# A change to a kernel

A Trainium2 kernel in raw Bass. Each change is traced through the code before it is run; then its result is given, and at the end why.

## The inputs

From the reference program:

~~~python
kernel_name = 'mk_adaln_ffn_d2_seqx_r8_31f2a5'
~~~

The reference program's inputs, by name, type and shape:

~~~text
x: float32 [4, 256, 256]
fside_BxSxS_0: float32 [4, 256, 256]
cond_512: float32 [4, 64]
L0_cond_w: float32 [256]
L0_cond_u: float32 [256]
L0_ffn_ln_w: float32 [256]
L0_ffn_ff_ln_w: float32 [256]
L0_ffn_wq: float32 [256, 2048]
L0_ffn_wk: float32 [256, 512]
L0_ffn_wv: float32 [256, 512]
L0_ffn_wo: float32 [2048, 256]
L0_ffn_gate_w: float32 [256, 8]
L0_ffn_w1: float32 [8, 256, 896]
L0_ffn_w3: float32 [8, 256, 896]
L0_ffn_w2: float32 [8, 896, 256]
L1_cond_w: float32 [256]
L1_cond_u: float32 [256]
L1_ffn_w_gate: float32 [704, 256]
L1_ffn_w_up: float32 [704, 256]
L1_ffn_w_down: float32 [256, 704]
L1_ffn_up_reorder_index: int32 [256]
L1_ffn_down_reorder_index: int32 [704]
~~~

## The kernel

This version passes the check below. Parts that the changes do not touch are left out, as marked.

~~~python
import numpy as np
import concourse.bass as bass
from concourse import mybir
from contextlib import ExitStack
F32 = mybir.dt.float32
F16 = mybir.dt.float16
BF16 = mybir.dt.bfloat16
I32 = mybir.dt.int32
U32 = mybir.dt.uint32
ALU = mybir.AluOpType
ACT = mybir.ActivationFunctionType
AX = mybir.AxisListType
P = 128
B, S, D = 4, 256, 256
TT = S // P
NT = B * TT
C = D // P
H, KVH, HD = 16, 4, 128
NE, FF = 8, 896
FC = FF // P
FA, FB = 4 * P, FF - 4 * P
MT = 2 * B * S // P + NE - 1
# ... lines 23 to 25 left out
INTER = 704
# ... lines 27 to 29 left out
WS = 64.0
# ... lines 31 to 35 left out
ROUND = 8
# ... lines 37 to 42 left out
def constants():
# ... lines 44 to 47 left out
    rope = np.stack([np.concatenate([cos, cos]), np.concatenate([-sin, sin])], 1) / WS
    diag = np.where(np.arange(P)[None, :] > np.arange(P)[:, None], -1e38, 0.0)
    mask = np.concatenate([diag, np.zeros((P, P)), diag], 1)
    before = (np.arange(P)[:, None] < np.arange(P)[None, :]).astype(np.float32)
    iota = np.tile(np.arange(NE, dtype=np.float32), (P, 1))
    tiles = np.tile(np.arange(MT, dtype=np.float32), (P, 1))
    lane = np.tile(np.arange(P, dtype=np.float32), (P, 1))
# ... lines 55 to 61 stand in the diff
            return ctx.enter_context(nc.sbuf_tensor(name, shape, dt))
        def sem(name):
            return ctx.enter_context(nc.semaphore(name))
# ... lines 65 to 67 left out
        CN = P + BLK + P + P + NE + MT + P + NT + 2 * S
        con = sb("con", [P, CN])
        ident = con[:, 0:P]
        mask = con[:, P:P + BLK]
        before = con[:, P + BLK:2 * P + BLK]
# ... lines 73 to 97 left out
        oT = cut(areg, 10240, 8192, F16).rearrange("p (s h n) -> p s h n", s=2, h=H)
# ... lines 99 to 107 left out
        cond_buf = (recurrence_buffers(10240), recurrence_buffers(6912))
# ... lines 109 to 111 left out
        eh = cut(areg, 1024, FF)
# ... lines 113 to 126 left out
        gate, gsig, tval, tscaled, tgrid, gprod0, gprod1 = (cut(areg, 8832 + k * INTER, INTER) for k in range(7))
        upv0, upv1 = (cut(breg, 2048 + k * INTER, INTER) for k in range(2))
        gprods, upvs = (gprod0, gprod1), (upv0, upv1)
        x0 = sb("x0", [P, NT, D])
# ... lines 131 to 133 left out
        wln = sb("wln", [P, C])
        ffln = sb("ffln", [P, D])
        wu = sb("wu", [P, 4, C])
        cond = sb("cond", [P, B, 64])
# ... lines 138 to 159 left out
        pb = [ctx.enter_context(nc.psum_tensor(f"pb{i}", [P, 512], F32)) for i in range(2)]
        sc2 = ctx.enter_context(nc.psum_tensor("sc2", [P, 2, 512], F32))
        pt2 = ctx.enter_context(nc.psum_tensor("pt2", [P, 2, 512], F32))
        po = ctx.enter_context(nc.psum_tensor("po", [P, 512], F32))
        pw = ctx.enter_context(nc.psum_tensor("pw", [P, 512], F32))
# ... lines 165 to 175 left out
        cmp = sb("cmp", [P, MT * NE])
        tmap = sb("tmap", [P, 2, MT])
        tmi = sb("tmi", [1, MT], I32)
        endi = sb("endi", [1, NE], I32)
        identb = sb("identb", [P, P], BF16)
        rs = sb("rs", [P, 10, NT])
        place = sb("place", [P, 2, 2 * NT], I32)
        placef = sb("placef", [P, 2, 2 * NT])
        row_ids = sb("row_ids", [P, MT], I32)
# ... lines 185 to 202 stand in the diff
        s_x = [sem(f"x_in{b}") for b in range(B)]
        s_w = [sem(f"w_in{k}") for k in range(RING)]
        s_xs = [sem(f"xs_in{k}") for k in range(4)]
# ... lines 206 to 211 left out
        def load_expert(eng, e):
            base = (e % RING) * WEXP
            n = C * FF
# ... lines 215 to 217 left out
                          t["L0_ffn_w3"][e].rearrange("(c p) n -> p c n", p=P)).then_inc(s_w[e % RING], 16)
            eng.dma_start(wreg[:, base + 2 * n:base + WEXP].rearrange("p (c n) -> p c n", c=FC),
# ... lines 220 to 238 stand in the diff
            for n, w in (("L0_ffn_wq", H * HD), ("L0_ffn_wk", KVH * HD), ("L0_ffn_wv", KVH * HD)):
                sp.dma_start(stage[:, :, at:at + w], t[n].rearrange("(c p) n -> p c n", p=P)).then_inc(s["qkv_in"], 16)
                at += w
            sp.wait_ge(s["qkvhi_done"], 1)
            sp.wait_ge(s["qkvlo_done"], 2)
            sp.dma_start(stage_wo, t["L0_ffn_wo"].rearrange("(h p) n -> p h n", p=P)).then_inc(s["wo_in"], 16)
            sp.wait_ge(s["wolo_done"], 4)
            load_expert(sp, 0)
            for i in range(NT):
                sp.wait_ge(s["h2_ready"], i + 1)
                sp.dma_start(h2_dram[i * P:(i + 1) * P, :], h2[:, i, :]).then_inc(s["h2_out"], 16)
            sp.wait_ge(s["wo_done"], NT)
            load_expert(sp, 1)
            load_expert(sp, 2)
            sp.wait_ge(s["tmap_ready"], 1)
            for e in range(NE):
                if e >= RING:
                    last = sp.value_load(endi[0:1, e - RING:e - RING + 1], min_val=1, max_val=MT + 1)
                    sp.wait_ge(s["down_done"], last)
                    load_expert(sp, e)
                sp.wait_ge(s_w[e % RING], 48 * (e // RING + 1))
                sp.sem_inc(s["w_ready"], 1)
            for i in range(NT):
                sp.wait_ge(s["yo_ready"], i + 1)
# ... lines 263 to 268 stand in the diff
                if beside and u < 4:
                    beside(u)
# ... lines 271 to 279 left out
        def expert_steps(eng, step, ratio_piece, weight_piece, down_piece):
# ... lines 281 to 290 left out
            first = 2 * ROUND + 1
            step(first, 1)
            step(first + 1, 0)
            for k in range(2):
                step(first + 2 + k, 1 - k, [bound(down_piece, k, h) for h in range(2)])
            for n in range(first + 4, MT + 1):
                step(n, n % 2)
        def within(u, lag):
# ... lines 299 to 305 stand in the diff
                    pe.wait_ge(s["fT_copied"], b - 1)
                for c in range(C):
                    for i in range(TT):
                        last = nc.tensor.transpose(pb[b % 2][:, c * S + i * P:c * S + (i + 1) * P],
                                                   f_tok[:, b, i, c * P:(c + 1) * P], ident)
# ... lines 311 to 334 left out
            def split_products(bank, w, m, first=True, final=True):
                order = ((0, 0), (0, 1), (1, 0))
                for k, (a, b) in enumerate(order):
                    last = nc.tensor.matmul(bank, w(a), m(b), start=first and k == 0, stop=final and k == 2)
                return last
            def proj(n, bank, col, pair):
                for c in range(C):
# ... lines 342 to 347 stand in the diff
            pe.wait_ge(s["qkvlo_done"], 1)
            pe.wait_ge(s["fT_copied"], B)
            for n in range(KU):
                if n >= 2:
                    pe.wait_ge(s["swap_done"], n - 1)
                proj(n, pb[n % 2], H * HD + (n % KVH) * HD, n // KVH)
                if n >= 2:
                    pe.wait_ge(s["vlo_done"], n - 1)
                for c in range(C):
                    last = split_products((po, pw)[n % 2][:, :], lambda a: hT[:, a, c, n * P:(n + 1) * P],
# ... lines 358 to 360 left out
            def scores(u, buf):
# ... lines 362 to 364 left out
                kv, pair = (u % H) // (H // KVH), u // H
# ... lines 366 to 381 left out
            def weighted_values(u, buf):
# ... lines 383 to 385 left out
                kv, pair = (u % H) // (H // KVH), u // H
# ... lines 387 to 394 left out
            def route(i):
                pe.wait_ge(s["h2_ready"], i + 1)
                if i >= 2:
                    pe.wait_ge(s["h2T_copied"], i - 1)
                for c in range(C):
                    last = nc.tensor.transpose(pb[i % 2][:, c * P:(c + 1) * P], h2[:, i, c * P:(c + 1) * P], ident)
                last.then_inc(s["h2T_done"], 1)
                pe.wait_ge(s["h2T_copied"], i + 1)
                for c in range(C):
                    last = nc.tensor.matmul(po[:, i * NE:(i + 1) * NE], h2T[:, i % 2, c * P:(c + 1) * P], gate_w[:, c, :],
                                            start=c == 0, stop=c == C - 1)
                last.then_inc(s["gate_tile"], 1)
            def project_out(pair):
                pe.wait_ge(s["olo_done"], (pair + 1) * H)
# ... lines 409 to 423 stand in the diff
                    proj(None, pb[parity], (u % H) * HD, u // H)
                if within(u, 2):
# ... lines 426 to 436 left out
            pe.wait_ge(s["mk_ready"], 1)
            nc.tensor.matmul(po[:, 128:128 + NT * NE], before, MK, start=True, stop=True)
            nc.tensor.matmul(po[:, 256:256 + NT * NE], ones, MK, start=True, stop=True).then_inc(s["rank_done"], 1)
            for k in range(2 * NT):
                if k % NT == 0:
                    pe.wait_ge(s["hot_ready"], k // NT + 1)
                last = nc.tensor.matmul(pw[:, 0:MT], hot_place[:, k, :], hot_tile[:, k, :], start=k == 0, stop=k == 2 * NT - 1)
            last.then_inc(s["ids_done"], 1)
# ... lines 445 to 465 left out
            def x_transposes(n, k, piece=None):
                pe.wait_ge(s_xs[k], 16 * (n // 4 + 1))
                if not isinstance(n, int) or n >= 1:
                    pe.wait_ge(s["xT_copied"], n)
                if piece:
                    piece(po)
                for c in range(C):
                    last = nc.tensor.transpose(po[:, c * P:(c + 1) * P], xs[k][:, c * P:(c + 1) * P], ident)
                last.then_inc(s["xT_done"], 1)
            def up(n, parity, base, part):
                lo, w = (0, FA) if part == 0 else (FA, FB)
                for m in range(2):
                    bank = (pb[m] if part == 0 else sc2[:, m])[:, 0:w]
                    for c in range(C):
                        last = nc.tensor.matmul(bank, xsT[:, parity, c * P:(c + 1) * P],
# ... lines 481 to 487 stand in the diff
                    last = nc.tensor.transpose(pt2[:, c // 4, c % 4 * P:(c % 4 + 1) * P], hh[:, c * P:(c + 1) * P], ident)
                last.then_inc(s["hT_done"], 1)
            def down(n, parity, piece=None):
                pe.wait_ge(s["hTlo_done"], n + 1)
                pe.wait_ge(s["w2lo_done"], n + 1)
                if not isinstance(n, int) or n >= 1:
                    pe.wait_ge(s["y_copied"], n)
                if piece:
                    piece(pw)
                for c in range(FC):
                    last = split_products(pw[:, 0:D], lambda a: hhT[:, a, c, :], lambda a: w2s[parity][a][:, c, :], c == 0, c == FC - 1)
                last.then_inc(s["down_done"], 1)
            pe.wait_ge(s["tmap_ready"], 1)
            pe.wait_ge(s["identb_ready"], 1)
            pe.sem_inc(s["down_done"], 1)
# ... lines 503 to 506 left out
            def tile_step(n, parity, pieces=(None, None), place=None):
                fixed = isinstance(n, int)
                if not fixed or n < MT:
                    e, base = tile_base(n)
# ... lines 511 to 517 stand in the diff
                if not fixed or n < MT:
                    if not fixed or n + 1 < MT:
                        k = (n + 1) % 4 if fixed else (place[1] + 2) % 4
# ... lines 521 to 525 left out
            def quantised_transposes(i):
                pe.wait_ge(s["qx_ready"], i // 2 + 1)
                if i >= 1:
                    pe.wait_ge(s["qxT_copied"], i)
                else:
                    pe.wait_ge(s["xT_copied"], MT)
                for c in range(C):
                    last = nc.tensor.transpose(po[:, :].bitcast(BF16)[:, c * P:(c + 1) * P], qx[:, i // 2 % 2, i % 2, c * P:(c + 1) * P], identb[:, :])
                last.then_inc(s["qxT_done"], 1)
# ... lines 535 to 544 stand in the diff
                        for c in range(C):
                            last = nc.tensor.matmul(bank, qxT[:, c, :], q1w[:, m, c, k * IH:(k + 1) * IH],
                                                    start=c == 0, stop=c == C - 1)
                last.then_inc(s["gu_done"], 1)
            def inner_transposes(i):
                pe.wait_ge(s["qt_ready"], i + 1)
                if i >= 1:
                    pe.wait_ge(s["qtT_copied"], i)
                else:
                    pe.wait_ge(s["hTlo_done"], MT)
                for c in range(NI):
                    last = nc.tensor.transpose(pt2[0:IQ, 0, :].bitcast(BF16)[:, c * P:(c + 1) * P], qt[:, c * IQ:(c + 1) * IQ], identb[:, :])
                last.then_inc(s["qtT_done"], 1)
            def down_quantised(i):
                pe.wait_ge(s["qtT_copied"], i + 1)
                if i >= 1:
                    pe.wait_ge(s["yo_read"], i)
                else:
                    pe.wait_ge(s["y_copied"], MT)
                for c in range(NI):
                    last = nc.tensor.matmul(pw[:, 0:D], qtT[0:IQ, c, :], q1d[0:IQ, c, :], start=c == 0, stop=c == NI - 1)
                last.then_inc(s["dn_done"], 1)
# ... lines 567 to 575 left out
        def _(act):
# ... lines 577 to 580 left out
                act.wait_ge(s["act_link"], links[0])
            for b in range(B):
                act.dma_start(f_tok[:, b], tokens(t["fside_BxSxS_0"], b)).then_inc(s_f[b], 16)
# ... lines 584 to 605 stand in the diff
            for b in range(B):
                act.wait_ge(s_x[b], 16)
                nc.scalar.activation(sg[:, b, :], x_in[:, b, :], ACT.Sigmoid).then_inc(s["sg_exp"], 1)
            def split_high():
                act.wait_ge(s["qkv_in"], 48)
                for c in range(C):
                    for q in range(2):
                        nc.scalar.activation(qkv16[:, 0, c, 0:20 * HD].rearrange("p (h q i) -> p h q i", q=2, i=HD // 2)[:, :, q, :],
                                             stage[:, c, q:20 * HD:2].rearrange("p (h i) -> p h i", i=HD // 2), ACT.Copy, scale=WS)
                nc.scalar.activation(qkv16[:, 0, :, 20 * HD:], stage[:, :, 20 * HD:], ACT.Copy, scale=WS).then_inc(s["qkvhi_done"], 1)
            def squares(b):
                act.wait_ge(s["x0_ready"], b + 1)
                for i in range(TT):
                    last = nc.scalar.activation(t1[:, b % 2, i * D:(i + 1) * D], x0[:, b * TT + i, :], ACT.Square,
                                                accum_out=ssq[:, 0, b * TT + i:b * TT + i + 1])
                last.then_inc(s["ssq_ready"], 1)
            def hidden_high(b):
                act.wait_ge(s["hTp_done"], b + 1)
                for c in range(C):
# ... lines 625 to 631 stand in the diff
                    hidden_high(b - 1)
                if b + 2 < B:
                    exponentials_of_batch(b + 2, b % 2, cond_buf[0])
# ... lines 635 to 638 left out
            def swap_halves(n, parity):
                act.wait_ge(s["rope_done"], n + 1)
                if not isinstance(n, int) or n >= 2:
                    act.wait_ge(s["radd_done"], n - 1)
                nc.scalar.copy(t2[0:HH, parity, :], pb[parity][HH:HD, :])
                nc.scalar.copy(t2[HH:HD, parity, :], pb[parity][0:HH, :]).then_inc(s["swap_done"], 1)
# ... lines 645 to 654 left out
            def pT_high(u, parity):
# ... lines 656 to 658 left out
                nc.scalar.copy(pT[:, parity, 0], pt2[:, :, 0:BLK]).then_inc(s["pThi_done"], 1)
            def o_high(u):
                act.wait_ge(s["av_done"], u + 1)
                nc.scalar.copy(oT[:, 0, bass.ds(u % H, 1), :].rearrange("p a n -> p (a n)"), po[:, :]).then_inc(s["ohi_done"], 1)
            for n in range(KU):
                swap_halves(n, n % 2)
                act.wait_ge(s["v_done"], n + 1)
                nc.scalar.copy(v16[:, 0, n, :], (po, pw)[n % 2][:, :]).then_inc(s["vhi_done"], 1)
# ... lines 667 to 675 left out
            def wo_high(u):
                hs = slice(u * 4, u * 4 + 4)
                act.wait_ge(s["wo_in"], 16)
                nc.scalar.activation(wo16[:, 0, hs], stage_wo[:, hs], ACT.Copy, scale=WS).then_inc(s["wohi_done"], 1)
# ... lines 680 to 682 left out
            def squares_of_tile(i):
                act.wait_ge(s["x1a_done"], i + 1)
                nc.scalar.activation(h2[:, i, :], x0[:, i, :], ACT.Square, accum_out=ssq[:, 0, i:i + 1]).then_inc(s["ssq2_ready"], 1)
            def copy_h2T(i):
                act.wait_ge(s["h2T_done"], i + 1)
                if i >= 2:
                    act.wait_ge(s["gate_tile"], i - 1)
                nc.scalar.copy(h2T[:, i % 2, :], pb[i % 2][:, 0:D]).then_inc(s["h2T_copied"], 1)
# ... lines 691 to 695 left out
            act.wait_ge(s["d_ready"], 1)
            nc.scalar.activation(gts[:, :, 1], gts[:, :, 0], ACT.Exp).then_inc(s["ge_ready"], 1)
# ... lines 698 to 712 left out
            def copy_xT(n, parity, piece=None):
                act.wait_ge(s["xT_done"], n + 1)
                if piece:
                    piece(po)
                if not isinstance(n, int) or n >= 2:
                    act.wait_ge(s["upb_done"], n - 1)
                nc.scalar.copy(xsT[:, parity, :], po[:, 0:D]).then_inc(s["xT_copied"], 1)
            act.wait_ge(s["tmap_ready"], 1)
            act.wait_ge(s["h2_out"], 16 * NT)
            copy_xT(0, 0)
            def w2_high(n, parity):
                e = act.value_load(tmi[0:1, bass.ds(n, 1)], min_val=0, max_val=NE - 1)
                act.wait_ge(s["w_ready"], e + 1)
                if not isinstance(n, int) or n >= 2:
                    act.wait_ge(s["down_done"], n)
                nc.scalar.activation(w2s[parity][0].rearrange("p c n -> p (c n)"),
                                     wreg[:, bass.ds((e % RING) * WEXP + 2 * C * FF, FC * D)], ACT.Copy, scale=WS).then_inc(s["w2hi_done"], 1)
            for k in range(2):
                act.sem_inc(s_y[k], 16)
            def tile_step(n, parity, pieces=(None, None), place=None):
                fixed = isinstance(n, int)
                if place and place[1] in (0, 3):
                    k = place[1] // 3
                    exponentials_of_batch(place[0] * 2 + (B + k), k, cond_buf[1])
# ... lines 737 to 744 stand in the diff
                        act.wait_ge(s["down_done"], n)
                    nc.scalar.copy(hhT[:, 0, 0:4, :], pt2[:, 0, :].rearrange("p (c n) -> p c n", c=4))
                    nc.scalar.copy(hhT[:, 0, 4:FC, :], pt2[:, 1, 0:FB].rearrange("p (c n) -> p c n", c=FC - 4)).then_inc(s["hT_copied"], 1)
                if not fixed or n + 1 < MT:
                    copy_xT(n + 1, 1 - parity, pieces[0])
# ... lines 750 to 756 stand in the diff
                        pieces[1](pw)
                    act.wait_ge(s_y[1 - parity], 16 * ((n + 1) // 2))
                    nc.scalar.activation(ysb[:, 1 - parity, :], pw[:, 0:D], ACT.Copy, scale=1.0 / WS).then_inc(s["y_copied"], 1)
                    act.wait_ge(s["y_copied"], n)
                    act.dma_start(ys_dram[bass.ds((n - 1) * P, P), :], ysb[:, 1 - parity, :]).then_inc(s_y[1 - parity], 16)
            expert_steps(act, tile_step, ratio_piece, weight_piece, down_piece)
            def input_gate(p):
                act.wait_ge(s["x1_ready"], p + 1)
                if p >= 1:
                    act.wait_ge(s["qx_ready"], p)
                nc.scalar.activation(xsig, x1[:, 2 * p:2 * p + 2, :].rearrange("p i n -> p (i n)"), ACT.Sigmoid)\
                    .then_inc(s["sgx_ready"], 1)
            def copy_qxT(i):
                act.wait_ge(s["qxT_done"], i + 1)
                if i >= 1:
# ... lines 772 to 779 stand in the diff
            input_gate(0)
            copy_qxT(0)
# ... lines 782 to 784 left out
            for i in range(NT):
                if i + 1 < NT:
                    gate_of_tile(i + 1)
                act.wait_ge(s["inv_ready"], i + 1)
                nc.scalar.activation(tscaled, tval, ACT.Copy, scale=rs[:, 8, i:i + 1]).then_inc(s["scaled_ready"], 1)
# ... lines 790 to 793 left out
                act.wait_ge(s["qtT_done"], i + 1)
                if i >= 1:
                    act.wait_ge(s["dn_done"], i)
                nc.scalar.copy(qtT[0:IQ, :, :], pt2[0:IQ, 0, :].bitcast(BF16).rearrange("p (c n) -> p c n", c=NI)).then_inc(s["qtT_copied"], 1)
        @block.vector
        def _(dve):
# ... lines 800 to 805 left out
            def clamp_keys(b):
                dve.wait_ge(s["fT_copied"], b + 1)
                if b >= 2:
# ... lines 809 to 816 stand in the diff
            link(V.reciprocal(tf[:, 3, :], tf[:, 2, :]))
            V.tensor_scalar(tf[:, 4, :], tf[:, 3, :], 0.5, 0.5, ALU.mult, ALU.add)
            link(V.tensor_scalar(tf[:, 5, :], tf[:, 3, :], 0.2, 0.8, ALU.mult, ALU.add))
            dve.wait_ge(s["dec_exp"], 1)
            for l in range(2):
# ... lines 822 to 827 stand in the diff
            def scans(E, fwd, bwd, decay_of):
                for c in range(C):
                    a = decay_of(c).to_broadcast([P, S])
                    for k in range(2):
                        src = E[:, k, c * S:(c + 1) * S]
# ... lines 833 to 851 left out
            def first_input(b):
                dve.wait_ge(s["sg_exp"], b + 1)
                dve.wait_ge(s["rat_done"], b + 1)
                V.tensor_tensor(x0[:, TT * b:TT * (b + 1), :].rearrange("p i n -> p (i n)"), sc2[:, b % 2, :], sg[:, b, :], ALU.mult)\
                    .then_inc(s["x0_ready"], 1)
            def normalise_rows(b):
# ... lines 858 to 860 left out
                for i in range(TT):
                    k = b * TT + i
                    last = V.tensor_scalar(xn[:, i * D:(i + 1) * D], x0[:, k, :], ssq[:, 2, k:k + 1], None, ALU.mult)
# ... lines 864 to 869 stand in the diff
                last.then_inc(s["hlo_done"], 1)
            for b in range(B):
                mixing_ratio(b)
                if b + 2 < B:
                    clamp_keys(b + 2)
                if b >= 2:
                    hidden_low(b - 2)
                if b >= 1:
                    normalise_rows(b - 1)
# ... lines 879 to 884 stand in the diff
                    return stage[:, c, h0 * HD + q:h1 * HD:2].rearrange("p (h i) -> p h i", i=HD // 2)
                return qkv16[:, w, c, h0 * HD:h1 * HD].rearrange("p (h q i) -> p h q i", q=2, i=HD // 2)[:, :, q, :]
            def low_lanes(c, q, h0, h1):
                return V.scalar_tensor_tensor(lanes(1, c, q, h0, h1), lanes(2, c, q, h0, h1), WS, lanes(0, c, q, h0, h1),
# ... lines 889 to 892 left out
            V.scalar_tensor_tensor(qkv16[:, 1, :, (H + KVH) * HD:], stage[:, :, (H + KVH) * HD:], WS, qkv16[:, 0, :, (H + KVH) * HD:],
# ... lines 894 to 905 left out
            def times_sin(n):
                dve.wait_ge(s["swap_done"], n + 1)
                V.tensor_tensor(batches_of(t2[:, n % 2, :]), batches_of(t2[:, n % 2, :]),
                                rope_sin.rearrange("p (a n) -> p a n", a=1).to_broadcast([P, 2, S]), ALU.mult).then_inc(s["sin_done"], 1)
            def v_low(i):
                dve.wait_ge(s["vhi_done"], i + 1)
                V.tensor_tensor(v16[:, 1, i, :], (po, pw)[i % 2][:, :], v16[:, 0, i, :], ALU.subtract).then_inc(s["vlo_done"], 1)
# ... lines 913 to 931 left out
            def row_max(u, parity):
# ... lines 933 to 936 left out
                for b in range(2):
                    for qb in range(2):
                        o, w = (0, P) if qb == 0 else (P, 2 * P)
                        k = 2 * b + qb
                        last = V.tensor_tensor_reduce(out=pr[:, parity, b, o:o + w], in0=sc2[:, b, o:o + w], in1=mask[:, o:o + w],
                                                      scale=1.0, scalar=-3e38, op0=ALU.add, op1=ALU.max,
# ... lines 943 to 946 left out
            def pT_low(u, parity):
                dve.wait_ge(s["pThi_done"], u + 1)
                V.tensor_tensor(pT[:, parity, 1], pt2[:, :, 0:BLK], pT[:, parity, 0], ALU.subtract).then_inc(s["pTlo_done"], 1)
            def o_low(u):
                dve.wait_ge(s["ohi_done"], u + 1)
                V.tensor_tensor(oT[:, 1, bass.ds(u % H, 1), :].rearrange("p a n -> p (a n)"), po[:, :],
                                oT[:, 0, bass.ds(u % H, 1), :].rearrange("p a n -> p (a n)"), ALU.subtract).then_inc(s["olo_done"], 1)
            def step(u, parity):
# ... lines 955 to 961 left out
                    pT_low(u - 4, parity)
                if within(u, 5):
# ... lines 964 to 970 stand in the diff
                dve.wait_ge(s["wohi_done"], u + 1)
                V.scalar_tensor_tensor(wo16[:, 1, hs], stage_wo[:, hs], WS, wo16[:, 0, hs], ALU.mult, ALU.subtract).then_inc(s["wolo_done"], 1)
            attention_steps(dve, step, lambda: [residual(n) for n in range(4)], wo_low)
            def second_norm(i):
                dve.wait_ge(s["rstd2_ready"], i + 1)
                V.scalar_tensor_tensor(h2[:, i, :], x0[:, i, :], ssq[:, 2, i:i + 1], ffln[:, :], ALU.mult, ALU.mult)\
                    .then_inc(s["h2_ready"], 1)
# ... lines 978 to 1000 left out
            V.tensor_tensor(MK, M1, M2, ALU.add).then_inc(s["mk_ready"], 1)
            V.memset(car[:, 0:NE], 0.0).then_inc(s["d_ready"], 1)
            dve.wait_ge(s["ge_ready"], 1)
# ... lines 1004 to 1006 left out
            dve.wait_ge(s["rank_done"], 1)
# ... lines 1008 to 1032 left out
            for k in range(2):
                V.tensor_tensor(hot_place[:, k * NT:(k + 1) * NT], iota_p.rearrange("p (a n) -> p a n", a=1).to_broadcast([P, NT, P]),
                                over(placef[:, 1, k * NT:(k + 1) * NT], P), ALU.is_equal).then_inc(s["hot_ready"], 1)
# ... lines 1036 to 1040 left out
            dve.wait_ge(s["ids_done"], 1)
            V.tensor_copy(row_ids[:, :], pw[:, 0:MT]).then_inc(s["ids_ready"], 1)
            V.tensor_scalar(endi[0:1, :], ex8[0:1, 2, :], 1.0, None, ALU.add).then_inc(s["tmap_ready"], 1)
            V.tensor_copy(identb[:, :], ident).then_inc(s["identb_ready"], 1)
# ... lines 1045 to 1068 left out
            def weight_pieces(m, link):
# ... lines 1070 to 1074 left out
                def scale():
# ... lines 1076 to 1081 left out
                    link(V.tensor_tensor(r3, r3, wi.rearrange("p (k a) -> p k a", a=1).to_broadcast([q, k, n]), ALU.mult))
# ... lines 1083 to 1089 left out
                        dve.wait_ge(s["rqT_done"], 2)
                    V.tensor_tensor(rq[0:q, 0:k * n], r, g, ALU.subtract).then_inc(s["rq_ready"], 1)
                return [scale, grids, round_up, round_down]
# ... lines 1093 to 1100 stand in the diff
            def w2_low(n, parity):
                e = dve.value_load(tmi[0:1, bass.ds(n, 1)], min_val=0, max_val=NE - 1)
                dve.wait_ge(s["w2hi_done"], n + 1)
                V.scalar_tensor_tensor(w2s[parity][1].rearrange("p c n -> p (c n)"),
                                       wreg[:, bass.ds((e % RING) * WEXP + 2 * C * FF, FC * D)], WS,
                                       w2s[parity][0].rearrange("p c n -> p (c n)"), ALU.mult, ALU.subtract).then_inc(s["w2lo_done"], 1)
            def hT_low(n):
                dve.wait_ge(s["hT_copied"], n + 1)
                V.tensor_tensor(hhT[:, 1, 0:4, :], pt2[:, 0, :].rearrange("p (c n) -> p c n", c=4), hhT[:, 0, 0:4, :], ALU.subtract)
                V.tensor_tensor(hhT[:, 1, 4:FC, :], pt2[:, 1, 0:FB].rearrange("p (c n) -> p c n", c=FC - 4), hhT[:, 0, 4:FC, :],
                                ALU.subtract).then_inc(s["hTlo_done"], 1)
# ... lines 1112 to 1142 left out
            dve.wait_ge(s["xsum_ready"], 1)
            dve.wait_ge(s["ratio1_copied"], B)
            dve.wait_ge(s["scale_in"], 16)
            def combine(p):
# ... lines 1147 to 1152 left out
                last.then_inc(s["x1_ready"], 1)
            def scale_of_rows(at, value, i, n, done=None):
# ... lines 1155 to 1159 left out
                if done:
                    last.then_inc(done, 1)
                else:
                    link(last)
            def quantise_input(p):
                i = 2 * p
                dve.wait_ge(s["sgx_ready"], p + 1)
                link(V.tensor_tensor(xmix, xsig, ratio1[:, i:i + 2, :].rearrange("p i n -> p (i n)"), ALU.mult))
                scale_of_rows(2, xmix.rearrange("p (i n) -> p i n", i=2), i, 2)
                V.tensor_tensor(rs[:, 1, i:i + 2], rs[:, 3, i:i + 2], rs[:, 3, i:i + 2], ALU.mult)
                for k in range(2):
                    last = V.tensor_scalar(xval[:, k * D:(k + 1) * D], xmix[:, k * D:(k + 1) * D], rs[:, 4, i + k:i + k + 1], None, ALU.mult)
                link(last)
                if p >= 2:
                    dve.wait_ge(s["qxT_done"], i - 2)
                round_e4m3(link, qx[:, p % 2].rearrange("p i n -> p (i n)"), xval, xgrid).then_inc(s["qx_ready"], 1)
            def gate_rows(i):
                dve.wait_ge(s["gu_done"], i + 1)
                if i >= 1:
# ... lines 1179 to 1185 stand in the diff
                    dve.wait_ge(s["scaled_ready"], i)
                link(V.scalar_tensor_tensor(tval, gprods[i % 2], rs[:, 1, i:i + 1], upvs[i % 2], ALU.mult, ALU.mult))
                scale_of_rows(6, tval, i, 1, s["inv_ready"])
            def round_inner(i):
                dve.wait_ge(s["scaled_ready"], i + 1)
                if i >= 1:
                    dve.wait_ge(s["qtT_done"], i)
                round_e4m3(link, qt[:, :], tscaled, tgrid).then_inc(s["qt_ready"], 1)
            def output_rows(i):
                k = i % 2
                dve.wait_ge(s["dn_done"], i + 1)
# ... lines 1197 to 1217 left out
        def _(pool):
            G = nc.gpsimd
            links = [0]
            def link(ins):
                links[0] += 1
# ... lines 1223 to 1229 stand in the diff
            def recurrence_inputs(l, b):
                n = l * B + b
                E, U = cond_buf[l][0][:, b % 2], cond_buf[l][1][:, b % 2]
# ... lines 1233 to 1236 left out
                if l == 0:
                    pool.wait_ge(s["ek_ready"], b + 1)
# ... lines 1239 to 1244 stand in the diff
                last.then_inc(s["ku_ready"], 1)
                pool.wait_ge(s["uexp_ready"], n + 1)
                if l == 1:
                    G.tensor_tensor(E[:, 0, :], E[:, 1, :], fT[:, b, :], ALU.mult)
                link(G.tensor_tensor(U[:, 0, :], U[:, 1, :], fT[:, b, :], ALU.mult))
                G.tensor_tensor(U, U, E, ALU.subtract).then_inc(s["u_ready"], 1)
# ... lines 1251 to 1259 left out
            def rope_sum(n, parity):
                pool.wait_ge(s["swap_done"], n + 1)
                G.tensor_tensor(t2[:, parity, :].rearrange("p (b n) -> p b n", b=2), t2[:, parity, :].rearrange("p (b n) -> p b n", b=2),
                                rope_sin.rearrange("p (a n) -> p a n", a=1).to_broadcast([P, 2, S]), ALU.mult).then_inc(s["sin_done"], 1)
# ... lines 1264 to 1269 stand in the diff
                pool.wait_ge(s["recip_done"], u + 1)
                for qb in range(2):
                    o, w = (0, P) if qb == 0 else (P, 2 * P)
                    last = G.tensor_tensor(pr[:, parity, 1, o:o + w], pr[:, parity, 1, o:o + w],
                                           sums[:, parity, 1, 2 + qb:3 + qb].to_broadcast([P, w]), ALU.mult)
# ... lines 1275 to 1282 left out
            pool.wait_ge(s["didx_in"], 16)
# ... lines 1284 to 1287 left out
            for i in range(NT):
                pool.wait_ge(s["ssq2_ready"], i + 1)
                rstd(i, 1, s["rstd2_ready"])
            gather_rows("L1_ffn_w_gate")
            pool.wait_ge(s["h2_out"], 16 * NT)
            pool.wait_ge(s["ids_ready"], 1)
            def gather_tiles(*tiles):
                for n in tiles:
                    if n >= 4:
                        pool.wait_ge(s["xT_done"], n - 3)
# ... lines 1298 to 1322 left out
            G.tensor_tensor(x0[:, :, :].rearrange("p i n -> p (i n)"), x0[:, :, :].rearrange("p i n -> p (i n)"),
                            x_in[:, :, :].rearrange("p b n -> p (b n)"), ALU.add).then_inc(s["xsum_ready"], 1)
# ... lines 1325 to 1327 left out
            G.dma_start(srow[:, :], scale_dram.rearrange("(a n) -> a n", a=1).to_broadcast([P, 2 * INTER + D])).then_inc(s["scale_in"], 16)
            pool.wait_ge(s["u_used"], 2 * B)
            pool.wait_ge(s_y[0], 16 * ((MT + 1) // 2 + 1))
            pool.wait_ge(s_y[1], 16 * (MT // 2 + 1))
# ... lines 1332 to 1335 left out
                                             in_offset=bass.IndirectOffsetOnAxis(ap=sloti[:, k, i:i + 1], axis=0)).then_inc(s_g[p % 2], 16)
            def add_input(i):
# ... lines 1338 to 1344 stand in the diff
            gather_pair(0)
            gather_pair(1)
# ... lines 1347 to 1374 left out
~~~

## The check

Each version is built for the chip and then run in the instruction-level simulator with its race detector on. The run must end, and the outputs must be finite and agree with the reference within bounds. A version can fail by a data race, a semaphore race, a deadlock, NaN or inf, wrong values, a read of memory that it has not written, or a refusal by the build. The simulator fills memory that was never written with NaN and refuses most reads of bytes that still belong to an earlier tile. The race detector takes semaphore waits and drains, with what follows from them, as order. Queue order serves between TensorE's matmuls and transposes, except in the row-tile case below; on another engine it does not order a compute instruction's write after an earlier compute instruction's read, whatever the distance. It also counts as data races, when nothing orders them, two engines on one PSUM bank and 32-partition quadrant, reads included; two matmuls from different row tiles of one tiling mode into one bank and quadrant; and two Pool instructions in which different Q7 cores both read or both write the same 16 partitions, the cores being counted from each operand's start partition. A wait on an engine's compute instruction covers its earlier compute instructions. Most reads of SBUF or PSUM bytes last written under another tensor's name are refused, padding included.

## Change 1, to the kernel above

~~~diff
--- before.py
+++ after.py
@@ -55,7 +55,7 @@
     token = np.arange(NT)[None, :] * P + np.arange(P)[:, None]
     consts = np.concatenate([np.eye(P), mask, before, np.ones((P, P)), iota, tiles, lane, token, rope.reshape(P, -1)], 1)
     return np.ascontiguousarray(consts, dtype=np.float32)
-def build(nc, t, out, dbg=None):
+def build(nc, t, out):
     ctx = ExitStack()
     with ctx:
         def sb(name, shape, dt=F32):
@@ -185,18 +185,18 @@
         h2_dram = nc.dram_tensor("h2_dram", (NT * P, D), F32).ap()
         scale_dram = nc.dram_tensor("scale_dram", (2 * INTER + D,), F32).ap()
         ys_dram = nc.dram_tensor("ys_dram", (SLOTS, D), F32).ap()
-        names = """con_in par_in qkv_in wo_in didx_in gatew_in upw_in downw_in h2_out hot_ready ids_done ids_ready
+        names = """ident_in con_in par_in norm_in qkv_in wo_in didx_in h2_out hot_ready ids_done ids_ready
             fT_done fT_copied kmin_ready tfsum tf_exp dec_exp sg_exp ku_ready uexp_ready u_ready u_used
             ratT_ready rat_done x0_ready ssq_ready rstd_ready xn_ready hTp_done hi_done hlo_done act_link dve_link pool_link
             qkvhi_done qkvlo_done wohi_done wolo_done
             swap_done sin_done proj_done rope_done radd_done v_done vhi_done vlo_done
             score_done max_done nmax_done exp_done recip_done norm_done norm2_done pT_done pThi_done pTlo_done
             av_done ohi_done olo_done wo_done x1a_done
-            ssq2_ready rstd2_ready h2_ready h2T_done h2T_copied gate_done lg_ready d_ready ge_ready mk_ready rank_done tmap_ready
+            ssq2_ready rstd2_ready h2_ready h2T_done h2T_copied d_ready ge_ready mk_ready rank_done tmap_ready
             rq_ready rqT_done rq_copied ratio1_copied scale_out scale_in side_link wscale_ready
-            w_ready tiles_done xs_free xT_done xT_copied upa_done upb_done expa_done expb_done silua_done silub_done
-            hT_done hT_copied hTlo_done w2hi_done w2lo_done down_done y_copied moe_link
-            x1_ready xsum_ready g0_ready up_ready inv_ready scaled_ready p_ready sgx_ready qx_ready qxT_done qxT_copied gu_done g_ready ge1_ready gu_read qt_ready qtT_done qtT_copied dn_done yo_ready out_done
+            w_ready xT_done xT_copied upa_done upb_done silu_a_done silu_b_done inner_a_done inner_b_done
+            hT_done hT_copied hTlo_done w2hi_done w2lo_done down_done y_copied
+            x1_ready xsum_ready gate_ready up_ready inv_ready scaled_ready p_ready sgx_ready qx_ready qxT_done qxT_copied gu_done gsig_ready qt_ready qtT_done qtT_copied dn_done yo_ready
             dve_paused identb_ready rows_in gate_tile yo_read g1_ready e_ready ek_ready""".split()
         s = {n: sem(n) for n in names}
         s_f = [sem(f"f_in{b}") for b in range(B)]
@@ -220,19 +220,21 @@
                           t["L0_ffn_w2"][e].rearrange("(c p) n -> p c n", p=P)).then_inc(s_w[e % RING], 16)
         @block.sync
         def _(sp):
-            sp.dma_start(con[:, :], t["consts"]).then_inc(s["con_in"], 16)
+            sp.dma_start(ident, t["consts"][:, 0:P]).then_inc(s["ident_in"], 16)
+            sp.dma_start(cond[:, :, :], t["cond_512"].rearrange("(a b) n -> a b n", a=1).to_broadcast([P, B, 64]))\
+                .then_inc(s["par_in"], 16)
             with nc.allow_non_contiguous_dma(reason="short vectors, one element a partition"):
                 for k, n in enumerate(("L0_cond_w", "L0_cond_u", "L1_cond_w", "L1_cond_u")):
                     sp.dma_start(wu[:, k], t[n].rearrange("(c p) -> p c", p=P)).then_inc(s["par_in"], 16)
-                sp.dma_start(wln[:, :], t["L0_ffn_ln_w"].rearrange("(c p) -> p c", p=P)).then_inc(s["par_in"], 16)
+            sp.dma_start(con[:, P:], t["consts"][:, P:]).then_inc(s["con_in"], 16)
+            with nc.allow_non_contiguous_dma(reason="short vectors, one element a partition"):
+                sp.dma_start(wln[:, :], t["L0_ffn_ln_w"].rearrange("(c p) -> p c", p=P)).then_inc(s["norm_in"], 16)
                 sp.dma_start(didx[:, :], t["L1_ffn_down_reorder_index"].rearrange("(c p) -> p c", p=IQ))\
                     .then_inc(s["didx_in"], 16)
-            sp.dma_start(cond[:, :, :], t["cond_512"].rearrange("(a b) n -> a b n", a=1).to_broadcast([P, B, 64]))\
-                .then_inc(s["par_in"], 16)
             sp.dma_start(ffln[:, :], t["L0_ffn_ff_ln_w"].rearrange("(a n) -> a n", a=1).to_broadcast([P, D]))\
-                .then_inc(s["par_in"], 16)
+                .then_inc(s["norm_in"], 16)
             sp.dma_start(gate_w[:, :, :], t["L0_ffn_gate_w"].rearrange("(c p) n -> p c n", p=P))\
-                .then_inc(s["par_in"], 16)
+                .then_inc(s["norm_in"], 16)
             for b in range(B):
                 sp.dma_start(x_in[:, b].rearrange("p (i d) -> p i d", i=TT), tokens(t["x"], b)).then_inc(s_x[b], 16)
             at = 0
@@ -263,6 +265,8 @@
                 sp.dma_start(out.rearrange("b s d -> (b s) d")[i * P:(i + 1) * P, :], yo[:, i % 2]).then_inc(s_o[i % 2], 16)
             for k in range(2):
                 sp.wait_ge(s_o[k], 16 * NT // 2)
+        def wo_bank(n):
+            return pw[:, 0:D] if n % 2 else po[:, 0:D] if n < 4 else pt2[:, 0, 0:D]
         def attention_steps(eng, step, middle, beside=None):
             for u in range(LAG):
                 step(u, u % 2)
@@ -299,7 +303,7 @@
             return not isinstance(u, int) or lag <= u < QU + lag
         @block.tensor
         def _(pe):
-            pe.wait_ge(s["con_in"], 16)
+            pe.wait_ge(s["ident_in"], 16)
             for b in range(B):
                 pe.wait_ge(s_f[b], 16)
                 if b >= 2:
@@ -342,6 +346,8 @@
                     last = split_products(bank[:, :], lambda a: qkv16[:, a, c, bass.ds(col, HD)],
                                           lambda a: hT[:, a, c, bass.ds(pair * PAIR, PAIR)], c == 0, c == C - 1)
                 last.then_inc(s["proj_done"], 1)
+            pe.wait_ge(s["con_in"], 16)
+            pe.wait_ge(s["norm_in"], 48)
             pe.wait_ge(s["hlo_done"], B)
             pe.wait_ge(s["hi_done"], B)
             pe.wait_ge(s["qkvhi_done"], 1)
@@ -409,15 +415,17 @@
                 pe.wait_ge(s["wolo_done"], 4)
                 for i in range(4):
                     n = 4 * pair + i
-                    if n >= 1:
-                        pe.wait_ge(s["x1a_done"], n)
+                    if n >= 2:
+                        pe.wait_ge(s["x1a_done"], n - 1)
                     for h in range(H):
-                        last = split_products(pw[:, 0:D], lambda a: oT[:, a, h, i * P:(i + 1) * P],
+                        last = split_products(wo_bank(n), lambda a: oT[:, a, h, i * P:(i + 1) * P],
                                               lambda a: wo16[:, a, h, :], h == 0, h == H - 1)
                     last.then_inc(s["wo_done"], 1)
                     if pair == 1 and i < 3:
                         for j in ((0, 1), (2, 3), (4,))[i]:
                             route(j)
+                if pair == 0:
+                    pe.wait_ge(s["x1a_done"], 4)
             def step(u, parity):
                 if within(u, 0):
                     pe.wait_ge(s["swap_done"], KU + u - 1)
@@ -481,7 +489,7 @@
                                                 wreg[:, bass.ds(base + (m * C + c) * FF + lo, w)], start=c == 0, stop=c == C - 1)
                 last.then_inc(s["upa_done" if part == 0 else "upb_done"], 1)
             def h_transposes(n):
-                pe.wait_ge(s["silub_done"], n + 1)
+                pe.wait_ge(s["inner_b_done"], n + 1)
                 if not isinstance(n, int) or n >= 1:
                     pe.wait_ge(s["hTlo_done"], n)
                 for c in range(FC):
@@ -511,7 +519,7 @@
                     pe.wait_ge(s["w_ready"], e + 1)
                     pe.wait_ge(s["xT_copied"], n + 1)
                     if not fixed or n >= 1:
-                        pe.wait_ge(s["silua_done"], n)
+                        pe.wait_ge(s["inner_a_done"], n)
                     up(n, parity, base, 0)
                 if not fixed or n >= 1:
                     h_transposes(n - 1)
@@ -535,10 +543,10 @@
             def gate_up(i):
                 pe.wait_ge(s["qxT_copied"], i + 1)
                 if i >= 1:
-                    pe.wait_ge(s["g0_ready"], i)
+                    pe.wait_ge(s["gate_ready"], i)
                     pe.wait_ge(s["up_ready"], i)
                 else:
-                    pe.wait_ge(s["silub_done"], MT)
+                    pe.wait_ge(s["inner_b_done"], MT)
                 for m in range(2):
                     for k in range(2):
                         bank = (pb[k] if m == 0 else sc2[:, k])[:, 0:IH]
@@ -584,22 +592,26 @@
             def copy_fT(b):
                 act.wait_ge(s["fT_done"], b + 1)
                 nc.scalar.copy(fT[:, b, :], pb[b % 2][:, :]).then_inc(s["fT_copied"], 1)
+            def exponential_of_keys(n, parity, bufs):
+                E = bufs[0][:, parity]
+                first = bufs is cond_buf[0]
+                act.wait_ge(s["kmin_ready" if first else "ku_ready"], n + 1)
+                nc.scalar.activation(E[:, 1, :], E[:, 1, :], ACT.Exp).then_inc(s["ek_ready"], 1)
+            def exponential_of_sums(n, parity, bufs):
+                U = bufs[1][:, parity]
+                act.wait_ge(s["ku_ready"], n + 1)
+                nc.scalar.activation(U[:, 1, :], U[:, 1, :], ACT.Exp).then_inc(s["uexp_ready"], 1)
             def exponentials_of_batch(n, parity, bufs):
-                E, U = bufs[0][:, parity], bufs[1][:, parity]
-                first = isinstance(n, int) and n < B
-                act.wait_ge(s["kmin_ready" if first else "ku_ready"], n + 1)
-                e = nc.scalar.activation(E[:, 1, :], E[:, 1, :], ACT.Exp)
-                if first:
-                    e.then_inc(s["ek_ready"], 1)
-                    act.wait_ge(s["ku_ready"], n + 1)
-                nc.scalar.activation(U[:, 1, :], U[:, 1, :], ACT.Exp).then_inc(s["uexp_ready"], 1)
+                exponential_of_keys(n, parity, bufs)
+                exponential_of_sums(n, parity, bufs)
             copy_fT(0)
+            exponential_of_keys(0, 0, cond_buf[0])
             copy_fT(1)
             act.wait_ge(s["tfsum"], 1)
             nc.scalar.activation(tf[:, 1, :], tf[:, 0, :], ACT.Exp, scale=-1.0).then_inc(s["tf_exp"], 1)
             link(nc.scalar.activation(dec[:, 0, :, :], wu[:, 0:4:2, :], ACT.Exp))
             nc.scalar.activation(dec[:, 1, :, :], dec[:, 0, :, :], ACT.Exp, scale=-1.0).then_inc(s["dec_exp"], 1)
-            exponentials_of_batch(0, 0, cond_buf[0])
+            exponential_of_sums(0, 0, cond_buf[0])
             copy_fT(2)
             copy_fT(3)
             exponentials_of_batch(1, 1, cond_buf[0])
@@ -625,7 +637,7 @@
                     last = nc.scalar.activation(hT[:, 0, c, b * S:(b + 1) * S], pt2[:, b % 2, c * S:(c + 1) * S],
                                                 ACT.Copy, scale=wln[:, c:c + 1])
                 last.then_inc(s["hi_done"], 1)
-            act.wait_ge(s["par_in"], 16 * 8)
+            act.wait_ge(s["norm_in"], 48)
             for b in range(B):
                 squares(b)
                 if b >= 1:
@@ -737,8 +749,8 @@
                 if not fixed or n < MT:
                     act.wait_ge(s["upa_done"], n + 1)
                     if not fixed or n >= 1:
-                        act.wait_ge(s["silub_done"], n)
-                    nc.scalar.activation(eh[:, 0:FA], pb[0][:, :], ACT.Silu).then_inc(s["expa_done"], 1)
+                        act.wait_ge(s["inner_b_done"], n)
+                    nc.scalar.activation(eh[:, 0:FA], pb[0][:, :], ACT.Silu).then_inc(s["silu_a_done"], 1)
                 if not fixed or n >= 1:
                     act.wait_ge(s["hT_done"], n)
                     if not fixed or n >= 2:
@@ -750,7 +762,7 @@
                 if not fixed or n < MT:
                     w2_high(n, parity)
                     act.wait_ge(s["upb_done"], n + 1)
-                    nc.scalar.activation(eh[:, FA:FF], sc2[:, 0, 0:FB], ACT.Silu).then_inc(s["expb_done"], 1)
+                    nc.scalar.activation(eh[:, FA:FF], sc2[:, 0, 0:FB], ACT.Silu).then_inc(s["silu_b_done"], 1)
                 if not fixed or n >= 1:
                     act.wait_ge(s["down_done"], n + 1)
                     if pieces[1]:
@@ -772,8 +784,8 @@
                     act.wait_ge(s["gu_done"], i)
                 nc.scalar.copy(qxT[:, :, :], po[:, 0:P].bitcast(BF16).rearrange("p (c n) -> p c n", c=C)).then_inc(s["qxT_copied"], 1)
             def gate_of_tile(i):
-                act.wait_ge(s["g0_ready"], i + 1)
-                nc.scalar.activation(gsig, gate, ACT.Sigmoid, scale=rs[:, 3, i:i + 1]).then_inc(s["ge1_ready"], 1)
+                act.wait_ge(s["gate_ready"], i + 1)
+                nc.scalar.activation(gsig, gate, ACT.Sigmoid, scale=rs[:, 3, i:i + 1]).then_inc(s["gsig_ready"], 1)
                 if i >= 2:
                     act.wait_ge(s["inv_ready"], i - 1)
                 nc.scalar.copy(upvs[i % 2].rearrange("p (k n) -> p k n", k=2), sc2[:, :, 0:IH]).then_inc(s["up_ready"], 1)
@@ -809,8 +821,7 @@
                     dve.wait_ge(s["u_used"], b - 1)
                 V.tensor_scalar(cond_buf[0][0][:, b % 2, 1, :], fT[:, b, :], 30.0, None, ALU.min).then_inc(s["kmin_ready"], 1)
             clamp_keys(0)
-            clamp_keys(1)
-            dve.wait_ge(s["par_in"], 16 * 8)
+            dve.wait_ge(s["par_in"], 16 * 5)
             V.tensor_reduce(out=tf[:, 0, :], in_=cond[:, :, :], axis=AX.X, op=ALU.add).then_inc(s["tfsum"], 1)
             dve.wait_ge(s["tf_exp"], 1)
             link(V.tensor_scalar(tf[:, 2, :], tf[:, 1, :], 1.0, None, ALU.add))
@@ -822,6 +833,7 @@
                 for c in range(C):
                     last = V.tensor_scalar(decay[:, l, c, :], tf[:, 4, :], dec[:, 1, l, c:c + 1], None, ALU.mult)
             link(last)
+            clamp_keys(1)
             for c in range(C):
                 V.tensor_copy(cond1[:, :, c], decay[:, 1, c, :])
             V.tensor_copy(cond1[:, :, C], tf[:, 5, :])
@@ -864,6 +876,8 @@
                 last.then_inc(s["xn_ready"], 1)
             def hidden_low(b):
                 dve.wait_ge(s["hi_done"], b + 1)
+                if b == 0:
+                    dve.wait_ge(s["norm_in"], 48)
                 for c in range(C):
                     last = V.scalar_tensor_tensor(hT[:, 1, c, b * S:(b + 1) * S], pt2[:, b % 2, c * S:(c + 1) * S], wln[:, c:c + 1],
                                                   hT[:, 0, c, b * S:(b + 1) * S], ALU.mult, ALU.subtract)
@@ -879,6 +893,7 @@
                 first_input(b)
             hidden_low(B - 2)
             normalise_rows(B - 1)
+            dve.wait_ge(s["con_in"], 16)
             dve.wait_ge(s["qkvhi_done"], 1)
             def lanes(w, c, q, h0, h1):
                 if w == 2:
@@ -964,7 +979,7 @@
                     o_low(u - 5)
             def residual(n):
                 dve.wait_ge(s["wo_done"], n + 1)
-                V.scalar_tensor_tensor(x0[:, n, :], pw[:, 0:D], 1.0 / (WS * WS), x0[:, n, :],
+                V.scalar_tensor_tensor(x0[:, n, :], wo_bank(n), 1.0 / (WS * WS), x0[:, n, :],
                                        ALU.mult, ALU.add).then_inc(s["x1a_done"], 1)
             def wo_low(u):
                 hs = slice(u * 4, u * 4 + 4)
@@ -1093,8 +1108,8 @@
             def silu(n, part):
                 lo, hi = (0, FA) if part == 0 else (FA, FF)
                 b = pb[1][:, 0:FA] if part == 0 else sc2[:, 1, 0:FB]
-                done = s["silua_done" if part == 0 else "silub_done"]
-                dve.wait_ge(s["expa_done" if part == 0 else "expb_done"], n + 1)
+                done = s["inner_a_done" if part == 0 else "inner_b_done"]
+                dve.wait_ge(s["silu_a_done" if part == 0 else "silu_b_done"], n + 1)
                 if part == 0 and (not isinstance(n, int) or n >= 1):
                     dve.wait_ge(s["hT_done"], n)
                 V.tensor_tensor(hh[:, lo:hi], eh[:, lo:hi], b, ALU.mult).then_inc(done, 1)
@@ -1179,7 +1194,7 @@
                     dve.wait_ge(s["p_ready"], i)
                 for k in range(2):
                     last = V.tensor_tensor(gate[:, k * IH:(k + 1) * IH], pb[k][:, 0:IH], srow[:, k * IH:(k + 1) * IH], ALU.mult)
-                last.then_inc(s["g0_ready"], 1)
+                last.then_inc(s["gate_ready"], 1)
             def inner_rows(i):
                 dve.wait_ge(s["p_ready"], i + 1)
                 if i >= 1:
@@ -1223,7 +1238,6 @@
                 ins.then_inc(s["pool_link"], 1)
                 pool.wait_ge(s["pool_link"], links[0])
             link(G.memset(nhalf[:, :], -0.5))
-            pool.wait_ge(s["par_in"], 16 * 8)
             def rstd(first, count, done):
                 link(G.tensor_scalar(ssq[:, 1, first:first + count], ssq[:, 0, first:first + count], 1.0 / D, EPS, ALU.mult, ALU.add))
                 G.tensor_tensor(ssq[:, 2, first:first + count], ssq[:, 1, first:first + count], nhalf[:, 0:count], ALU.pow).then_inc(done, 1)
@@ -1239,6 +1253,8 @@
                     G.tensor_tensor(E[:, 0, :], E[:, 1, :], fT[:, b, :], ALU.mult).then_inc(s["e_ready"], 1)
                 else:
                     G.tensor_scalar(E[:, 1, :], fT[:, b, :], 30.0, None, ALU.min)
+                if n == 0:
+                    pool.wait_ge(s["par_in"], 16 * 5)
                 for c in range(C):
                     last = G.tensor_scalar(U[:, 1, c * S:(c + 1) * S], fT[:, b, c * S:(c + 1) * S], wu[:, 2 * l + 1, c:c + 1], 30.0,
                                            ALU.add, ALU.min)
@@ -1264,6 +1280,7 @@
                 if not isinstance(n, int) or n >= KU + 2:
                     pool.wait_ge(s["score_done"], n - KU - 1)
                 rotated(n, parity, qr[:, parity, :])
+            pool.wait_ge(s["con_in"], 16)
             for n in range(KU):
                 rotated(n, n % 2, kT[:, n % KVH, n // KVH * PAIR:(n // KVH + 1) * PAIR])
             def normalise_second(u, parity):
@@ -1338,7 +1355,7 @@
                 pool.wait_ge(s["yo_read"], i + 1)
                 G.tensor_tensor(yo[:, i % 2, :], yo[:, i % 2, :], x1[:, i, :], ALU.add).then_inc(s["yo_ready"], 1)
             def gate_times(i):
-                pool.wait_ge(s["ge1_ready"], i + 1)
+                pool.wait_ge(s["gsig_ready"], i + 1)
                 G.tensor_tensor(gprods[i % 2], gate, gsig, ALU.mult)
                 pool.wait_ge(s["up_ready"], i + 1)
                 G.tensor_tensor(upvs[i % 2], upvs[i % 2], srow[:, INTER:2 * INTER], ALU.mult).then_inc(s["p_ready"], 1)
~~~

### Trace

1. The hunks in order.
- `build` loses `dbg`. The name list drops unused-looking names, adds `ident_in`, `norm_in`, and renames the gate/silu semaphores.
- SP: `con` is loaded in two parts (`ident_in`, `con_in`). `par_in` now covers `cond` and four `wu` loads; `norm_in` covers `wln`, `ffln`, `gate_w`.
- New `wo_bank(n)`: `pw`, `po`, or `pt2` bank 0.
- PE starts on `ident_in`; `con_in` and `norm_in` 48 are awaited before the projections.
- `project_out` uses `wo_bank`, waits `x1a_done` n-1, and adds a wait for 4 after pair 0.
- PE waits are renamed.
- ACT: exponentials are split, keys of batch 0 are hoisted, `ek_ready` is incremented in both layers, and `norm_in` replaces `par_in`.
- DVE: `clamp_keys(1)` moves down; `par_in` 80, `norm_in` 48 and `con_in` waits; `residual` reads `wo_bank(n)`.
- Pool: the leading `par_in` wait moves into `recurrence_inputs`; `con_in` is awaited before the `kT` rotations.

2. DMA counts. `par_in`: one `cond` plus four `wu` loads is 5 × 16 = 80, and both waits ask for 80. `norm_in`: `wln`, `ffln`, `gate_w` is 48, and every wait asks for 48. `con_in` and `ident_in` have one DMA each. The Trainium skill's DMA page warns that an intermediate value on a shared semaphore says nothing about which bytes landed; here every wait asks for the full total, so no partial count is trusted.

3. Who reads `con` before it lands? PE's early transposes read only `ident`, after `ident_in`. DVE waits `con_in` before the lane work and so before rope, mask, iota. Pool waits it before `rotated(n, n % 2, kT...)`. PE waits it before the projections and so before `before` and `ones`. DVE's late `V.tensor_copy(identb[:, :], ident)` has no `ident_in` wait of its own, but `clamp_keys(0)` waits `fT_copied` 1, which follows `fT_done`, which follows PE's `ident_in`. The two DMAs write disjoint columns 0:P and P:CN. Ordered.

4. Who reads `wu`, `cond`, `wln`, `ffln`, `gate_w`? ACT's `ACT.Exp` on `wu[:, 0:4:2, :]` follows `tfsum` 1, which DVE gives after `par_in` 80. Pool reads `wu[:, 2 * l + 1, ...]` for n = 0 directly after its new wait; later batches come later on that queue. ACT's `hidden_high(0)` follows `norm_in` 48. DVE's `hidden_low(0)` waits 48 under `if b == 0`, and is called at b = 2 before any other `wln` or `ffln` read on DVE. PE's `gate_w` read in `route` is behind its own 48. At layer 1 an extra wait would already be met.

5. Start-up chain, run by hand. PE transposes batches 0 and 1. ACT: `copy_fT(0)` gives `fT_copied` 1; DVE `clamp_keys(0)` gives `kmin_ready` 1; ACT `exponential_of_keys(0)` gives `ek_ready` 1; ACT `copy_fT(1)`. DVE sums `cond`, giving `tfsum` 1; ACT gives `tf_exp`, then `dec_exp`. Pool sees `ek_ready` 1, then `par_in`, and gives `ku_ready` 1; ACT `exponential_of_sums(0)` proceeds. ACT then copies 2 and 3; PE needs only `fT_copied` 1 and 2. For batch 1 ACT needs `kmin_ready` 2: DVE reaches `clamp_keys(1)` after `dec_exp`, which ACT issued earlier. No cycle. The last static batch keeps its old order.

6. Is DVE's parameter work broken by the moved clamp? It sits after `link(last)` and before the `cond1` copies, and touches only `fT` and the E half of buffer 1. The linked wait still precedes the reads of `decay`.

7. `first = bufs is cond_buf[0]`: callers pass the same tuple elements, so layer 0 waits `kmin_ready` and layer 1 waits `ku_ready`. `ek_ready` now climbs to 8. Its waits are `b + 1`, at most 4, at layer 0; increment 5 needs `ku_ready` 5, which Pool gives after all of them. No wait can be met by a wrong increment. At layer 1 Pool's read of E follows `uexp_ready`, which covers the earlier ACT instruction.

8. Banks of `wo_bank` for n = 0..7: po, pw, po, pw, pt2[0], pw, pt2[0], pw. Reuse: n = 2 waits `x1a_done` 1, so residual 0 has read po. n = 3 waits 2, for residual 1 on pw. n = 5 waits 4, for residual 3 on pw. n = 6 waits 5, for residual 4 on pt2. n = 7 waits 6. Each pair of banks alternates, so PE never writes the bank DVE may be reading.

9. Is po still occupied when n = 0 starts? `project_out(0)` waits `olo_done` 16, and `o_low` waits `ohi_done`, so both readers of head 15 are through. Could weighted values of u = 16 already be in po? The middle's exact position is left out, but the unit's matmuls are likely behind `project_out(0)`, which reads `oT` for all heads. Hence po likely holds nothing pending.

10. After pair 0, the next weighted values write po while residual 2 could be reading. The line `if pair == 0: pe.wait_ge(s["x1a_done"], 4)` closes this for residual 2 and also residual 3. DVE's middle runs residual 0..3 needing only `wo_done` 1..4, all issued before that wait, so no deadlock arises.

11. Pair 1 in pt2 bank 0: `olo_done` 32 implies the last weighted values finished, hence `pTlo_done` and `pThi_done` for every unit; the bank is free. `route(0)` and `route(1)` write po and pb, not pt2; po was released in step 10. Each new group starts with `start` at h = 0. The next pt2 writer, `h_transposes(0)`, waits `inner_b_done` 1, a DVE instruction after residual 6, so its read is covered. PE's other pair 1 waits are only looser, so interleaving with `second_norm` cannot newly block.

12. Renames: `gate_ready`, `gsig_ready`, `inner_a_done`, `inner_b_done`, `silu_a_done`, `silu_b_done` match on both sides in every printed use. Uses of dropped names, or of `dbg`, in left-out lines are not visible. Operands remain legal: DVE reads one PSUM tensor of [P, 256].

13. Weighed up: no fault emerges. The riskiest new access is the po bank for n = 2 against the next unit's weighted values, closed by the wait for `x1a_done` 4. The forecast is a pass, with residual doubt only over left-out lines.

Verdict before the run: it passes the check (chance of passing: 88 in 100).

### Result

The version passed the check.

## Why change 1 passed

A near version failed with a semaphore race:

~~~text
SemaphoreRace: SP (I-58) increments semaphore 100:con_in from 16 to 32 and is not ordered after PE (I-203)'s wait for it >= 16, which can be met by SP (I-52) (incremented it to 16) and also by this update: on hardware the wait may pass after either.
~~~

From that version to this one:

~~~diff
--- before.py
+++ after.py
@@ -186,5 +186,5 @@
         scale_dram = nc.dram_tensor("scale_dram", (2 * INTER + D,), F32).ap()
         ys_dram = nc.dram_tensor("ys_dram", (SLOTS, D), F32).ap()
-        names = """con_in par_in norm_in qkv_in wo_in didx_in h2_out hot_ready ids_done ids_ready
+        names = """ident_in con_in par_in norm_in qkv_in wo_in didx_in h2_out hot_ready ids_done ids_ready
             fT_done fT_copied kmin_ready tfsum tf_exp dec_exp sg_exp ku_ready uexp_ready u_ready u_used
             ratT_ready rat_done x0_ready ssq_ready rstd_ready xn_ready hTp_done hi_done hlo_done act_link dve_link pool_link
@@ -221,5 +221,5 @@
         @block.sync
         def _(sp):
-            sp.dma_start(ident, t["consts"][:, 0:P]).then_inc(s["con_in"], 16)
+            sp.dma_start(ident, t["consts"][:, 0:P]).then_inc(s["ident_in"], 16)
             sp.dma_start(cond[:, :, :], t["cond_512"].rearrange("(a b) n -> a b n", a=1).to_broadcast([P, B, 64]))\
                 .then_inc(s["par_in"], 16)
@@ -304,5 +304,5 @@
         @block.tensor
         def _(pe):
-            pe.wait_ge(s["con_in"], 16)
+            pe.wait_ge(s["ident_in"], 16)
             for b in range(B):
                 pe.wait_ge(s_f[b], 16)
@@ -347,5 +347,5 @@
                                           lambda a: hT[:, a, c, bass.ds(pair * PAIR, PAIR)], c == 0, c == C - 1)
                 last.then_inc(s["proj_done"], 1)
-            pe.wait_ge(s["con_in"], 32)
+            pe.wait_ge(s["con_in"], 16)
             pe.wait_ge(s["norm_in"], 48)
             pe.wait_ge(s["hlo_done"], B)
@@ -894,5 +894,5 @@
             hidden_low(B - 2)
             normalise_rows(B - 1)
-            dve.wait_ge(s["con_in"], 32)
+            dve.wait_ge(s["con_in"], 16)
             dve.wait_ge(s["qkvhi_done"], 1)
             def lanes(w, c, q, h0, h1):
@@ -1281,5 +1281,5 @@
                     pool.wait_ge(s["score_done"], n - KU - 1)
                 rotated(n, parity, qr[:, parity, :])
-            pool.wait_ge(s["con_in"], 32)
+            pool.wait_ge(s["con_in"], 16)
             for n in range(KU):
                 rotated(n, n % 2, kT[:, n % KVH, n // KVH * PAIR:(n // KVH + 1) * PAIR])
~~~

The riskiest spot is the split load of `con`. Its first piece now releases PE early, while the second is still to come from the same queue. The passing version gives each piece its own semaphore: `sp.dma_start(ident, ...)` increments `ident_in`, and PE starts on `pe.wait_ge(s["ident_in"], 16)`. The other piece increments `con_in` once, and PE, DVE and Pool wait for that whole total of 16.

The near version put both loads on `con_in`, for a total of 32, and PE's first wait asked for 16. The message names SP I-52 (to 16), SP I-58 (16 to 32) and PE I-203's wait >= 16. I-52 is likely the `ident` load and I-58 the rest. The later waits asked for 32, the full total, and were not the fault.

The deciding rule is behind the message: an increment that can also meet a wait which did not count it is a semaphore race when it is ordered neither after that wait nor after the increments that the wait counted. The Trainium skill's page on DMA bandwidth and descriptors gives the chip's reason: engines finish separately, so parts of two DMAs in flight can fill one count of 16 before the first has landed. `transpose` could then read stale `ident` bytes (not run on a chip).

The reused output banks hold through `x1a_done` n - 1 and the added wait for 4 after pair 0.

The trace in hindsight. The forecast was right. Steps 2 and 3 decided it: `ident_in` 16, `con_in` 16, `par_in` 5 × 16 = 80 and `norm_in` 3 × 16 = 48 are all full totals. Step 11's reason "po was released in step 10" is false for `route`: the weighted values of units 16 to 31 write `po` again after that wait, and it is `olo_done` 32, awaited by `project_out(1)`, that frees `po`. Step 9 inferred the order of `project_out(0)` against the next unit's matmuls without the left-out attention lines. Step 11's "The next pt2 writer, `h_transposes(0)`" is unverified, since left-out PE lines could write `pt2` earlier. Step 12 left dropped names in unseen lines open. The pass settles these doubts for the simulator's check only.

To carry over. When one DMA load is split so that a consumer can start on the first piece, check that each wait asks for the full total of its semaphore, or that the later increments are ordered after that wait or after the increments it counted. An early wait for 16 on a semaphore that a second DMA, ordered after neither, raises to 32 is a race.
